# A change to a kernel

A Trainium2 kernel in raw Bass. Each change is traced through the code before it is run; then its result is given, and at the end why.

## The inputs

The reference program's inputs, by name, type and shape:

~~~text
L0_attn_hidden_states: float32 [1, 2048, 512]
L0_attn_q_w: float32 [512, 512]
L0_attn_q_b: float32 [512]
L0_attn_k_w: float32 [512, 512]
L0_attn_k_b: float32 [512]
L0_attn_v_w: float32 [512, 512]
L0_attn_v_b: float32 [512]
L0_attn_o_w: float32 [512, 512]
L0_attn_o_b: float32 [512]
L0_ffn_sw1: float32 [256, 512]
L0_ffn_swg: float32 [256, 512]
L0_ffn_sw2: float32 [512, 256]
L0_ffn_rw1: float32 [16, 256, 128]
L0_ffn_rwg: float32 [16, 256, 128]
L0_ffn_rw2: float32 [16, 128, 256]
L0_ffn_Wg: float32 [16, 512]
L0_ffn_Wdown: float32 [128, 512]
L0_ffn_Wup: float32 [512, 128]
L0_ffn_biases: float32 [16]
L1_attn_w_qkv: float32 [512, 1536]
L1_attn_w_out: float32 [512, 512]
L1_attn_q_gamma: float32 [32]
L1_attn_k_gamma: float32 [32]
L1_ffn_w_router: float32 [512]
L1_ffn_wq: float32 [512, 2048]
L1_ffn_bq: float32 [2048]
L1_ffn_wk: float32 [512, 1024]
L1_ffn_bk: float32 [1024]
L1_ffn_wv: float32 [512, 1024]
L1_ffn_bv: float32 [1024]
L1_ffn_wo: float32 [2048, 512]
L1_ffn_w_gate: float32 [512, 2048]
L1_ffn_w_up: float32 [512, 2048]
L1_ffn_w_down: float32 [2048, 512]
L1_ffn_ln1_w: float32 [512]
L1_ffn_ln2_w: float32 [512]
~~~

## The kernel

This version passes the check below. Parts that the changes do not touch are left out, as marked.

~~~python
from contextlib import ExitStack
import numpy as np
import concourse.bass as bass
from concourse import mybir
P = 128
F32 = mybir.dt.float32
F32R = mybir.dt.float32r
BF16 = mybir.dt.bfloat16
U32 = mybir.dt.uint32
I32 = mybir.dt.int32
ALU = mybir.AluOpType
ACT = mybir.ActivationFunctionType
AX = mybir.AxisListType.X
T = 2048
D = 512
NT = T // P
NC = D // P
TB = 512
NB = T // TB
BT = TB // P
BANK = 512
# ... lines 22 to 24 left out
H0, HD = 16, 32
# ... lines 26 to 32 left out
def raw(ap):
    return ap.bitcast(F32)
class Chain:
    def __init__(self, eng, sem):
        self.eng, self.sem, self.n = eng, sem, 0
# ... lines 38 to 41 left out
def mm3(pe, out, parts, start=True, stop=True, **kw):
    last = None
    for n, ((ah, al), (bh, bl)) in enumerate(parts):
        end = n == len(parts) - 1
        pe.matmul(out, ah, bh, start=start and n == 0, stop=False, **kw)
        pe.matmul(out, ah, bl, start=False, stop=False, **kw)
        last = pe.matmul(out, al, bh, start=False, stop=stop and end, **kw)
    return last
def mm32(pe, out, parts, start=True, stop=True, **kw):
    last = None
    for n, (a, b) in enumerate(parts):
        last = pe.matmul(out, a, b, start=start and n == 0, stop=stop and n == len(parts) - 1, **kw)
# ... lines 54 to 57 left out
    def sb(self, name, shape, dt=F32):
        return self.stack.enter_context(self.nc.sbuf_tensor(self.tag + name, shape, dt))
# ... lines 60 to 98 left out
class SplitWeights:
    def __init__(self, G, M, tag, jobs, cols=1024, ring=2, stage=None, first=0, held=0):
        self.ring, self.first, self.held = ring, first, held
        self.w_in = [G.sem(f"{tag}w_in{n}") for n in range(ring)]
        self.w_hi, self.w_lo = G.sem(tag + "w_hi"), G.sem(tag + "w_lo")
        self.pieces, self.upto = [], []
        for hi, lo, src in jobs:
            chunks, n = src.shape[1], src.shape[2]
            step = max(1, min(chunks, cols // n))
            for c in range(0, chunks, step):
                part = slice(c * n, (c + step) * n)
                self.pieces.append((hi[:, part], lo[:, part], src[:, c:c + step, :]))
            self.upto.append(len(self.pieces))
        self.stage = stage or M.sb(tag + "stage", [P, ring, max(p[0].shape[1] for p in self.pieces)])
    def at(self, n):
        return self.stage[:, (n + self.first) % self.ring, 0:self.pieces[n][0].shape[1]]
    def load(self, queue, first=0, end=None):
        for n in range(first, len(self.pieces) if end is None else end):
            src = self.pieces[n][2]
            if n >= self.ring:
                queue.wait_ge(self.w_lo, n - self.ring + 1)
            queue.dma_start(self.at(n).rearrange("p (c n) -> p c n", c=src.shape[1]), src
                            ).then_inc(self.w_in[n % self.ring], 16)
    def high(self, act, first=0, end=None):
        for n in range(first, len(self.pieces) if end is None else end):
            hi = self.pieces[n][0]
            if n >= self.held:
                act.wait_ge(self.w_in[n % self.ring], 16 * ((n - self.held) // self.ring + 1))
            act.activation(hi, self.at(n), ACT.Copy).then_inc(self.w_hi, 1)
    def low(self, dve, first=0, end=None):
        for n in range(first, len(self.pieces) if end is None else end):
            hi, lo = self.pieces[n][:2]
            dve.wait_ge(self.w_hi, n + 1)
            dve.tensor_tensor(lo, self.at(n), raw(hi), ALU.subtract).then_inc(self.w_lo, 1)
    def ready(self, pe, job):
        pe.wait_ge(self.w_lo, self.upto[job])
def stage_keys(nc, G, I, S, weights):
# ... lines 136 to 139 left out
    k_mm, v_mm, kx_ready, e_ready, r_ready = (G.sem("kv_" + n) for n in ("k_mm", "v_mm", "kx", "e", "r"))
# ... lines 141 to 144 left out
    G.wt_out = G.sem("kv_wtout")
# ... lines 146 to 151 left out
    with ExitStack() as stack:
        M = Memory(nc, stack, "kv_")
# ... lines 154 to 172 left out
        def x(t, c):
            cols = slice(t * P, (t + 1) * P)
            return xTh[:, c, cols], xTl[:, c, cols]
# ... lines 176 to 202 left out
            def transposes(t):
                pe.wait_ge(xn_ready, t + 1)
                if t >= 2:
                    pe.wait_ge(lo_ready, t - 1)
                for c in range(NC):
                    last = pe.transpose(pss[XT[t % 2]][:, c * P:(c + 1) * P],
                                        xn[:, t % RING, c * P:(c + 1) * P], G.ident[:, :])
                last.then_inc(xt_ready, 1)
# ... lines 211 to 268 left out
        def _(act):
# ... lines 270 to 279 left out
            def high(t):
                act.wait_ge(xt_ready, t + 1)
                act.activation(xTh[:, :, t * P:(t + 1) * P], turned(t), ACT.Copy).then_inc(hi_ready, 1)
# ... lines 283 to 328 left out
        def _(dve):
# ... lines 330 to 346 left out
            def low(t):
                dve.wait_ge(hi_ready, t + 1)
                cols = slice(t * P, (t + 1) * P)
                dve.tensor_tensor(xTl[:, :, cols], turned(t), raw(xTh[:, :, cols]), ALU.subtract).then_inc(lo_ready, 1)
# ... lines 351 to 389 left out
            for t in range(NT):
                dve.wait_ge(k_mm, t + 1)
# ... lines 392 to 415 left out
        G.sum_of = sum_of
# ... lines 417 to 424 left out
def stage_experts(nc, G, I, S):
    xl_mm, xl_hi, xl_lo = (G.sem("ex_" + n) for n in ("xl_mm", "xl_hi", "xl_lo"))
    w_in, wb_in = ([G.sem(f"ex_{n}{k}") for k in range(2)] for n in ("w_in", "wb_in"))
    w_hi, w_lo, g_mm, u_mm, rw_done = (G.sem("ex_" + n) for n in ("w_hi", "w_lo", "g_mm", "u_mm", "rw"))
# ... lines 429 to 434 left out
    with ExitStack() as stack:
        M = Memory(nc, stack, "ex_")
# ... lines 437 to 447 left out
        G.acc = acc
# ... lines 449 to 454 left out
        def _(sp):
            def load(e, par, early):
                if not early:
                    sp.wait_ge(w_lo, e - 1)
                sp.dma_start(ws[:, par, :], I["ew"][bass.ds(e, 1), :, :].rearrange("a p n -> (a p) n")
                             ).then_inc(w_in[par], 16)
                if not early:
                    sp.wait_ge(rw_done, (e - 1) * U)
                sp.dma_start(wb[:, par, :], S.wscr[bass.ds(e, 1), :].rearrange("a n -> (a n)").partition_broadcast(P)
                             ).then_inc(wb_in[par], 16)
# ... lines 465 to 471 left out
        def _(pe):
# ... lines 473 to 481 left out
            def gates(i, k):
                n = i * 2 * U + k
                par, b, half = where(k % (2 * U))
                if k % U == 0:
                    wait(pe, w_lo, i * 2 + k // U + 1)
# ... lines 487 to 491 left out
                mm3(pe, gate[k % 2][:, :], [(w(par, HID + half * P), xl(b))]).then_inc(g_mm, 1)
            def ups(i, k):
# ... lines 494 to 496 left out
                mm3(pe, up[k % 2][:, :], [(w(par, half * P), xl(b))]).then_inc(u_mm, 1)
# ... lines 498 to 518 left out
        def _(act):
            def latent(b):
                act.wait_ge(xl_mm, b + 1)
                act.activation(xlh[:, b * TB:(b + 1) * TB], acc[b][:, :], ACT.Copy).then_inc(xl_hi, 1)
            def split(i, e):
# ... lines 524 to 526 left out
                act.activation(wh[:, e % 2, :], ws[:, e % 2, :], ACT.Copy).then_inc(w_hi, 1)
# ... lines 528 to 532 left out
            def high(i, k):
                n = i * 2 * U + k
                act.wait_ge(h_done, n + 1)
                wait(act, down_done, n - RING + 1)
                act.activation(hh[:, k % RING, :], h[:, k % RING, :], ACT.Copy).then_inc(hh_done, 1)
# ... lines 538 to 554 left out
        def _(pool):
            def split(i, e):
                n = i * 2 + e
                pool.wait_ge(w_hi, n + 1)
                pool.tensor_tensor(wl[:, e % 2, :], ws[:, e % 2, :], raw(wh[:, e % 2, :]), ALU.subtract).then_inc(w_lo, 1)
            def low(i, k):
                n = i * 2 * U + k
                pool.wait_ge(hh_done, n + 1)
                wait(pool, down_done, n - RING + 1)
                pool.tensor_tensor(hl[:, k % RING, :], h[:, k % RING, :], raw(hh[:, k % RING, :]), ALU.subtract
                                   ).then_inc(hl_done, 1)
# ... lines 566 to 573 left out
        def _(dve):
# ... lines 575 to 580 left out
            for b in range(NB):
                cols = slice(b * TB, (b + 1) * TB)
                dve.wait_ge(xl_hi, b + 1)
                dve.tensor_tensor(xll[:, cols], acc[b][:, :], raw(xlh[:, cols]), ALU.subtract).then_inc(xl_lo, 1)
# ... lines 585 to 609 left out
def stage_attend0(nc, G, I):
    q_mm, e_done, r_done, qp_done, z_mm, zi_done, zs_mm, zs_sb, a_mm, at_done, link, b_in = (
        G.sem("at_" + n) for n in ("q_mm", "e", "r", "qp", "z_mm", "zi", "zs_mm", "zs_sb", "a_mm", "at", "link", "b_in"))
    n_done, nqb_done, qh_done, ql_done, kv_hi, kv_lo, pair_done, second_done = (
        G.sem("at_" + n) for n in ("n", "nqb", "qh", "ql", "kv_hi", "kv_lo", "pair", "second"))
    G.u_mm = G.sem("o0_u_mm")
    acc_hi, acc_lo = G.sem("at_acc_hi"), G.sem("at_acc_lo")
    with ExitStack() as stack:
        M = Memory(nc, stack, "at_")
        qh, ql = G.wqh, G.wql
        weights = SplitWeights(G, M, "o0s_", [
            (h[:, :], l[:, :], I[n + "T"].rearrange("(c p) n -> p c n", p=P))
            for n, (h, l) in (("sw1", G.sw["sw1"]), ("swg", G.sw["swg"]), ("o", (qh, ql)))], cols=D, ring=NC, stage=G.stage)
# ... lines 623 to 641 left out
        def _(sp):
            sp.dma_start(qb[:, :], I["q_b"]).then_inc(b_in, 16)
            weights.load(sp)
        @block.tensor
        def _(pe):
            def queries(b, groups):
                cols = slice(b * TB, (b + 1) * TB)
                for g in groups:
# ... lines 650 to 652 left out
                    mm3(pe, G.ps[4 + n % 2][:, :], [((qh[:, c * D + g * P:c * D + (g + 1) * P], ql[:, c * D + g * P:c * D + (g + 1) * P]),
                                                 (G.xTh[:, c, cols], G.xTl[:, c, cols])) for c in range(NC)]).then_inc(q_mm, 1)
# ... lines 655 to 670 left out
            def attend(b, groups):
                for g in groups:
# ... lines 673 to 683 left out
                    mm3(pe, value_bank(n), [((kvh[:, g, :], kvl[:, g, :]), feature(n))]).then_inc(a_mm, 1)
# ... lines 685 to 712 left out
        def _(act):
            for b in range(NB):
                act.activation(G.acch[:, b * TB:(b + 1) * TB], G.acc[b][:, :], ACT.Copy).then_inc(acc_hi, 1)
            act.wait_ge(b_in, 16)
            act.mul(nqb[:, :], qb[:, :], -1.0).then_inc(nqb_done, 1)
            act.wait_ge(nqb_done, 1)
            def high(n):
                act.wait_ge(qp_done, n + 1)
                wait(act, a_mm, n - NC + 1)
                act.activation(feature(n)[0], G.X[:, n, :], ACT.Copy).then_inc(qh_done, 1)
            def features(b):
                for g in range(NC):
# ... lines 725 to 727 left out
                    act.wait_ge(q_mm, n + 1)
# ... lines 729 to 735 left out
            for b in range(NB):
# ... lines 737 to 741 left out
                for g in range(NC):
# ... lines 743 to 747 left out
                    act.activation(zs[:, n % 2, :], G.ps[n % 2][:, :], ACT.Copy).then_inc(zs_sb, 1)
                if b < NB - 1:
                    if cuts[b] == shared:
                        act.wait_ge(q_mm, UN)
                    weights.high(act, cuts[b], cuts[b + 1])
        @block.gpsimd
        def _(pool):
# ... lines 755 to 762 left out
            pool.tensor_tensor(kvl[:, :, :], G.kvb[:, :, :], raw(kvh[:, :, :]), ALU.subtract).then_inc(kv_lo, 1)
# ... lines 764 to 776 left out
            for n in range(UN):
                pool.wait_ge(qh_done, n + 1)
                hi, lo = feature(n)
                pool.tensor_tensor(lo, G.X[:, n, :], raw(hi), ALU.subtract).then_inc(ql_done, 1)
        @block.vector
        def _(dve):
            chain = Chain(dve, link)
            for b in range(NB):
                cols = slice(b * TB, (b + 1) * TB)
                dve.wait_ge(acc_hi, b + 1)
                dve.tensor_tensor(G.accl[:, cols], G.acc[b][:, :], raw(G.acch[:, cols]), ALU.subtract).then_inc(acc_lo, 1)
# ... lines 788 to 794 left out
            for b in range(NB):
# ... lines 796 to 805 left out
                dve.scalar_tensor_tensor(zz[:, b % 2, :], raw(zh[:, :]), second[:, :], zi[:, :], ALU.mult, ALU.add
# ... lines 807 to 809 left out
                for g in range(NC):
                    n = b * NC + g
                    if b == NB - 1 and 1 <= g <= 2:
                        weights.low(dve, cuts[b] + g - 1, cuts[b] + g)
# ... lines 814 to 816 left out
                if b < NB - 1:
                    weights.low(dve, cuts[b], cuts[b + 1])
def stage_output0(nc, G, I, S):
    names = ("r", "t", "h", "hh", "hl", "ath", "atl", "o_mm", "x1")
# ... lines 821 to 827 stand in the diff
    RING = 4
    xn_stored = [G.sem(f"b_xn_stored{n}") for n in range(RING)]
    with ExitStack() as stack:
        M = Memory(nc, stack, "o0_")
        w = dict(G.sw, o=(G.wqh, G.wql))
        jobs = []
        for name, src, cols in (("sw2", "sw2T", 2 * D), ("up", "wupT", D)):
            w[name] = (M.sb(name + "h", [P, cols], F32R), M.sb(name + "l", [P, cols], F32R))
            jobs.append((w[name][0][:, :], w[name][1][:, :], I[src].rearrange("(c p) n -> p c n", p=P)))
        jobs.append((G.qw[:, 0, :], G.qw[:, 1, :], I["w_qkv"][:, 0:D].rearrange("(c p) n -> p c n", p=P)))
        weights = SplitWeights(G, M, "o0w_", jobs, cols=D, ring=NC, stage=G.stage)
        QUERIES = weights.upto[1]
        PIECES = weights.upto[2]
# ... lines 841 to 852 left out
        def split(b, g):
            cols = slice(b * TB, (b + 1) * TB)
# ... lines 855 to 858 left out
        def halves_at(b, k):
            if b == 0:
# ... lines 861 to 867 stand in the diff
        def _(sp):
            weights.load(sp, 0, NC)
            sp.dma_start(wr[:, :], I["w_router"].partition_broadcast(P)).then_inc(wr_in, 16)
            sp.dma_start(ob[:, :], I["o_b"].partition_broadcast(P)).then_inc(b_in, 16)
# ... lines 872 to 877 left out
                sp.wait_ge(res_ready, t + 1)
                sp.dma_start(S.r[t * P:(t + 1) * P, :], G.X[:, t, :]).then_inc(r_stored, 16)
# ... lines 880 to 886 stand in the diff
                if t >= 1:
                    store(t - 1)
                if 1 <= t < NT - 1:
# ... lines 890 to 899 stand in the diff
        @block.gpsimd
        def _(pool):
            pool.wait_ge(b_in, 16)
            def biased(t):
                pool.wait_ge(x_in[t % 2], 16 * (t // 2 + 1))
                pool.tensor_tensor(xr[:, t % 2, :], xr[:, t % 2, :], ob[:, :], ALU.add).then_inc(xb_done, 1)
# ... lines 906 to 917 left out
        def _(pe):
            def shared(b):
                cols = slice(b * TB, (b + 1) * TB)
# ... lines 921 to 928 left out
            def output(t):
# ... lines 930 to 943 left out
                mm3(pe, G.ps[4 + t % 2][:, :], parts, start=False).then_inc(o_mm, 1)
            def transposes(t):
                pe.wait_ge(xn_ready, t + 1)
                if t < 2:
                    pe.wait_ge(h_done, 3)
                wait(pe, lo_ready, t - 1)
                for c in range(NC):
                    last = pe.transpose(G.ps[6 + t % 2][:, c * P:(c + 1) * P], xn[:, t % RING, c * P:(c + 1) * P],
                                        G.ident[:, :])
                last.then_inc(xt_ready, 1)
            def queries(t):
# ... lines 955 to 958 left out
                mm3(pe, G.ps[2 * t], [((G.xTh[:, c, t * P:(t + 1) * P], G.xTl[:, c, t * P:(t + 1) * P]),
                                       (G.qw[:, 0, c * D:(c + 1) * D], G.qw[:, 1, c * D:(c + 1) * D]))
                                      for c in range(NC)]).then_inc(q_mm, 1)
# ... lines 962 to 976 left out
        def _(act):
# ... lines 978 to 983 left out
            def highs(n):
                b, half = n // 2, n % 2
                act.wait_ge(h_done, n + 1)
                wait(act, o_mm, (b - 1) * BT)
                act.activation(hsh[:, b % 2, half, :], r[n % 2], ACT.Copy).then_inc(hh_done, 1)
            def attended(b, groups):
                if groups:
                    act.wait_ge(u_mm, 4 * (b + 1))
                for g in groups:
                    act.activation(split(b, g)[0], G.X[:, b * NC + g, :], ACT.Copy).then_inc(ath_done, 1)
            def normal(t):
# ... lines 995 to 999 left out
                if t >= RING:
                    act.wait_ge(xn_stored[t % RING], 16 * (t // RING))
# ... lines 1002 to 1007 stand in the diff
                               ACT.Copy).then_inc(hi_ready, 1)
            rectified(0)
            rectified(1)
            attended(0, (0, 1))
            highs(0)
            attended(0, (2, 3))
            highs(1)
            rectified(2)
            weights.high(act, 0, QUERIES)
            highs(2)
            for t in range(NT):
                b, k = t // BT, t % BT
                if t >= 2:
# ... lines 1021 to 1038 stand in the diff
            def gated(n):
                dve.wait_ge(t_done, n + 1)
                dve.wait_ge(u_mm, 2 * n + 2)
                dve.tensor_tensor(r[n % 2], G.ps[gate_bank(n) + 1][:, :], r[n % 2], ALU.mult).then_inc(h_done, 1)
            def lows(n):
                b, half = n // 2, n % 2
                dve.wait_ge(hh_done, n + 1)
                dve.tensor_tensor(hsl[:, b % 2, half, :], r[n % 2], raw(hsh[:, b % 2, half, :]), ALU.subtract
                                  ).then_inc(hl_done, 1)
            def attended(b, groups):
                for g in groups:
                    dve.wait_ge(ath_done, b * NC + g + 1)
                    hi, lo = split(b, g)
                    dve.tensor_tensor(lo, G.X[:, b * NC + g, :], raw(hi), ALU.subtract).then_inc(atl_done, 1)
            def total(t):
                dve.wait_ge(o_mm, t + 1)
                dve.wait_ge(xb_done, t + 1)
# ... lines 1056 to 1063 left out
            def scales(t):
                s = slice(t % 2, t % 2 + 1)
# ... lines 1066 to 1069 left out
                                         ).then_inc(rstd_ready, 1)
            def low(t):
                dve.wait_ge(hi_ready, t + 1)
# ... lines 1073 to 1078 stand in the diff
                dve.wait_ge(xn_ready, t + 1)
                wait(dve, sc_done, t)
                dve.scalar_tensor_tensor(weighed[:, :], xn[:, t % RING, :], 1.0, wr[:, :], ALU.mult, ALU.mult,
# ... lines 1082 to 1084 left out
            attended(0, (0, 1))
            lows(0)
            attended(0, (2, 3))
            lows(1)
            gated(2)
            weights.low(dve, 0, QUERIES)
            lows(2)
            dve.memset(G.score[:, :], 0.0)
            for t in range(NT):
                b, k = t // BT, t % BT
                total(t)
                variance(t)
                if t >= 2:
                    low(t - 2)
# ... lines 1099 to 1117 stand in the diff
    q_mm, k_mm, v_mm, sq_done, ms_done, sd_done, rs_done, sum_done, t2_done, y_done, yt_mm, hh_done, hl_done, v_sb, link, tables, ones_done = (
        G.sem("qkv_" + n) for n in names)
    tab_in, first_in, score_mm, score_sb, score_out = (
        G.sem("qkv_" + n) for n in ("tab_in", "first_in", "score_mm", "score_sb", "score_out"))
    qk_out, v_out = ([G.lasting_sem(f"qkv_{n}{k}") for k in range(2)] for n in ("qk_out", "v_out"))
# ... lines 1123 to 1133 stand in the diff
        y, t1, t2 = (M.sb(n, [P, 2, D]) for n in ("y", "t1", "t2"))
# ... lines 1135 to 1140 stand in the diff
        def store_heads(queue, t, k):
            for part, turned in enumerate((yh, yl)):
                queue.dma_start(S.qk[k, part, :, t * P:(t + 1) * P].rearrange("(g p) t -> p g t", p=P),
                                raw(turned[:, t % 2, k, :, :])).then_inc(qk_out[t % 2], 16)
        block = stack.enter_context(nc.Block())
        @block.sync
        def _(sp):
            def first_pair(b):
                for k in range(2):
                    sp.wait_ge(qk_out[k], 64 * (2 * b + 2))
                cols = slice(b * TB, (b + 1) * TB)
                for dst, which in ((G.q0, 0), (G.k0, 1)):
                    for n, part in enumerate((0, which, 1 - which)):
                        sp.dma_start(raw(dst[n * HD:(n + 1) * HD, :, cols]),
                                     S.qk[which, part, 0:2 * HD, cols].rearrange("(h d) t -> d h t", h=2)
                                     ).then_inc(first_in, 16)
# ... lines 1157 to 1171 stand in the diff
                    store_heads(sp, t, k)
                if t == BT:
                    sp.wait_ge(score_sb, 1)
                    sp.dma_start(S.score.rearrange("(t p) -> t p", p=P), scores).then_inc(score_out, 16)
                if t in (0, 1):
                    store_values(t)
                if 3 <= t < NT - 1:
# ... lines 1179 to 1184 stand in the diff
        def _(pe):
            def x(t, c):
                cols = slice(t * P, (t + 1) * P)
                return G.xTh[:, c, cols], G.xTl[:, c, cols]
            def product(t, n, bank):
                return mm3(pe, G.ps[bank], [(x(t, c), (w[n][0][:, c * D:(c + 1) * D], w[n][1][:, c * D:(c + 1) * D]))
                                            for c in range(NC)])
            def transposes(t):
                for k in range(2):
                    pe.wait_ge(y_done, 2 * t + k + 1)
                    wait(pe, hl_done, 2 * (t - 1) + k + 1)
                    if t == 0 and k == 1:
                        pe.wait_ge(score_sb, 1)
                    for g in range(NC):
                        last = pe.transpose(G.ps[6 + k][:, g * P:(g + 1) * P], y[:, k, g * P:(g + 1) * P], G.ident[:, :])
                    last.then_inc(yt_mm, 1)
            def queries(t):
                if t >= 2:
                    pe.wait_ge(sum_done, 2 * (t - 2) + 1)
                    product(t, "q", 2 * (t % 2)).then_inc(q_mm, 1)
# ... lines 1205 to 1223 stand in the diff
                else:
                    product(t, "v", 4 + t % 2).then_inc(v_mm, 1)
# ... lines 1226 to 1234 left out
            for t in range(3, NT):
                queries(t)
                keys(t)
                transposes(t - 1)
# ... lines 1239 to 1246 stand in the diff
                for k in range(2):
                    act.wait_ge(yt_mm, 2 * t + k + 1)
                    if t >= 2:
                        act.wait_ge(qk_out[t % 2], 64 * (t // 2))
                    act.activation(yh[:, t % 2, k, :, :], G.ps[6 + k].rearrange("p (g n) -> p g n", g=NC),
                                   ACT.Copy).then_inc(hh_done, 1)
            def squares(t, k):
                if k == 1:
                    act.wait_ge(k_mm, t + 1)
                elif t >= 2:
                    act.wait_ge(q_mm, t - 1)
                wait(act, ms_done, t)
                act.activation(sq[:, k, :], G.ps[2 * (t % 2) + k], ACT.Square).then_inc(sq_done, 1)
            def root(t):
                act.wait_ge(ms_done, t + 1)
# ... lines 1262 to 1280 stand in the diff
            value(0)
            root(1)
            high(0)
# ... lines 1284 to 1287 left out
            high(1)
            for t in range(3, NT):
                squares(t, 0)
                squares(t, 1)
                root(t)
                high(t - 1)
# ... lines 1294 to 1301 stand in the diff
        @block.gpsimd
        def _(pool):
# ... lines 1304 to 1309 left out
            pool.memset(vs[:, :, :, HD:2 * HD], 1.0).then_inc(ones_done, 1)
            for t in range(NT):
                pool.wait_ge(rs_done, t + 1)
                for k in range(2):
                    pool.wait_ge(sum_done, 2 * t + k + 1)
                    wait(pool, yt_mm, 2 * (t - 1) + k + 1)
                    pool.tensor_tensor(y[:, k, :].rearrange("p (h d) -> p h d", h=H0),
                                       t2[:, k, :].rearrange("p (h d) -> p h d", h=H0),
                                       rs[:, t % 2, k, :].unsqueeze(2).to_broadcast([P, H0, HD]), ALU.mult).then_inc(y_done, 1)
                if t == NT // 2:
# ... lines 1320 to 1329 stand in the diff
                    dve.tensor_tensor(yl[:, t % 2, k, :, :], G.ps[6 + k].rearrange("p (g n) -> p g n", g=NC),
                                      raw(yh[:, t % 2, k, :, :]), ALU.subtract).then_inc(hl_done, 1)
            def means(t):
                dve.wait_ge(sq_done, 2 * (t + 1))
                chain.done(dve.reduce_sum(ms[:, :, :], sq[:, :, :].rearrange("p k (h d) -> p k h d", h=H0), axis=AX))
# ... lines 1335 to 1340 left out
            def turned(t, k):
                dve.wait_ge(sq_done, 2 * t + k + 1)
                wait(dve, y_done, 2 * (t - 1) + k + 1)
                q4 = G.ps[2 * (t % 2) + k].rearrange("p (h d) -> p h d", h=H0)
                r4 = t2[:, k, :].rearrange("p (h d) -> p h d", h=H0)
                half = HD // 2
                dve.tensor_tensor(t1[:, k, :].rearrange("p (h d) -> p h d", h=H0), q4,
                                  tab[:, k, 0, t, :].unsqueeze(1).to_broadcast([P, H0, HD]), ALU.mult)
                for m in range(2):
                    sin = tab[:, k, 1, t, m * half:(m + 1) * half].unsqueeze(1).to_broadcast([P, H0, half])
                    last = dve.tensor_tensor(r4[:, :, m * half:(m + 1) * half],
                                             q4[:, :, (1 - m) * half:(2 - m) * half], sin, ALU.mult)
                last.then_inc(t2_done, 1)
# ... lines 1354 to 1363 stand in the diff
                turned(t, 0)
                means(t)
                turned(t, 1)
                inverses(t)
                low(t - 1)
            low(NT - 1)
class Plan:
    def __init__(self, b):
# ... lines 1372 to 1376 left out
        for qt in range(q0, q1):
            first = max(0, qt - back)
            count = qt - first + 1
            pieces = max(-(-count // BT), 2 if count == BT else 1)
            cuts = [first + count * k // pieces for k in range(pieces + 1)]
# ... lines 1382 to 1391 left out
def stage_attend1(nc, G, I, S):
# ... lines 1393 to 1403 left out
    q_in, k_in, v_in = ([G.sem(f"l1_{n}{k}") for k in range(2)] for n in ("q_in", "k_in", "v_in"))
# ... lines 1405 to 1407 left out
    w_in, w_hi, w_lo, on, ohi = (G.sem("l1_" + n) for n in ("w_in", "w_hi", "w_lo", "on", "ohi"))
# ... lines 1409 to 1416 left out
    with ExitStack() as stack:
        M = Memory(nc, stack, "l1_")
# ... lines 1419 to 1430 left out
        order, before = M.sb("order", [P, SEL]), M.sb("before", [P, P])
# ... lines 1432 to 1442 left out
        def _(sp):
            def load(pair, par, early):
                if not early:
                    sp.wait_ge(av_mm, (pair - 1) * KEYS)
                rows = bass.ds(pair * 2 * HD, 2 * HD)
                for dst, which, sem in ((q, 0, q_in[par]), (k, 1, k_in[par])):
                    for n, part in enumerate((0, which, 1 - which)):
                        sp.dma_start(raw(dst[par][n * HD:(n + 1) * HD, :, :]),
                                     S.qk[which, part, rows, :].rearrange("(h d) t -> d h t", h=2)).then_inc(sem, 16)
                load_values(pair, par)
# ... lines 1453 to 1464 left out
            for n in range(2):
                sp.wait_ge(G.qk_out[n], 64 * NT // 2)
                sp.wait_ge(G.v_out[n], 16 * NT // 2)
# ... lines 1468 to 1554 left out
        def _(pe):
            def maximum(i, n):
# ... lines 1557 to 1562 left out
                if kind == "chunk":
                    _, _, _, m, c, k0, k1 = sequence[n]
                    if h == 0 and m == 0 and c == 0:
# ... lines 1566 to 1568 left out
                        elif b == 0:
                            pe.wait_ge(q_in[par], (i + par) * 48)
                            pe.wait_ge(k_in[par], (i + par) * 48)
# ... lines 1572 to 1660 left out
        def _(pool):
            for n in range(2):
                pool.wait_ge(G.v_out[n], 16 * NT // 2)
# ... lines 1664 to 1683 left out
            pool.memset(raw(k[1][K3:KM, :, :]), 1.0).then_inc(far_ones, 1)
# ... lines 1685 to 1692 left out
        def _(act):
# ... lines 1694 to 1704 left out
            def output(i, u):
# ... lines 1706 to 1709 left out
                act.activation(ob[:, b % 2, :], G.ps[4], ACT.Copy).then_inc(o_sb, 1)
            def i_at_least(i, u, n):
                return not isinstance(i, int) or i * 2 * NB + u >= n
            def rows(i, n):
                u, kind, h = sequence[n][:3]
                if kind == "rows":
                    par, b, _, _, no = unit(i, u)
                    act.wait_ge(mr_mm, no + 1)
                    for h in range(2):
                        act.activation(q[par][K3:KM, h, b * TB:(b + 1) * TB], G.ps[5 + n % MB][h * HD:h * HD + 2, :],
                                       ACT.Copy).then_inc(mr_sb, 1)
            for at in due(0, -1, False):
                rows(*at)
            def body(i, first, last):
                for u in range(2 * NB):
                    for j in range(0, len(plans[u % NB].keys), 2):
# ... lines 1726 to 1733 left out
                        if last and u == 2 * NB - 1 and j == len(plans[u % NB].keys) - 2:
                            for g in range(NC):
                                act.wait_ge(on, g + 1)
                                act.activation(G.out_oh[:, g, :], G.out_o[:, g, :], ACT.Copy).then_inc(ohi, 1)
                        if last and u == NB + 1 and j < 4:
# ... lines 1739 to 1741 left out
                            act.activation(G.out_wh[:, half], wraw[:, j:j + 2, :].rearrange("p c n -> p (c n)"),
                                           ACT.Copy).then_inc(w_hi, 1)
# ... lines 1744 to 1747 left out
        def _(dve):
            chain = Chain(dve, link)
            for n in range(2):
                dve.wait_ge(G.v_out[n], 16 * NT // 2)
# ... lines 1752 to 1774 left out
            def negate(i, u):
# ... lines 1776 to 1784 left out
                dve.tensor_tensor(rows[:, :, :, 1:2], nm[:, :, :].unsqueeze(3), raw(rows[:, :, :, 0:1]),
                                  ALU.subtract).then_inc(m_done, 1)
# ... lines 1787 to 1851 left out
class Routed:
# ... lines 1853 to 1863 left out
        self.b_in = [G.sem(f"ro_b_in{k}") for k in range(3)]
    def load_bias(self, queue, I, k):
        FQ, FK = NHQ * HDF, NHK * HDF
        a, name, n = ((FQ, "bk", FK), (0, "bq", FQ), (FQ + FK, "bv", FK))[k]
        queue.dma_start(self.bias[:, a:a + n], I[name].partition_broadcast(P)).then_inc(self.b_in[k], 16)
# ... lines 1869 to 1892 left out
def stage_output1(nc, G, I, S, R, out):
    ohi, olo, on, o_mm, res, link = (G.sem("o1_" + n) for n in ("hi", "lo", "on", "mm", "res", "link"))
# ... lines 1895 to 1900 left out
    with ExitStack() as stack:
        M = Memory(nc, stack, "o1_")
# ... lines 1903 to 1957 left out
        def _(act):
            def high(b, g):
                act.wait_ge(on, (b - 1) * NC + g + 1)
                if b >= 3:
                    act.wait_ge(o_mm, (b - 1) * BT)
                act.activation(oh[b][:, g, :], o[b][:, g, :], ACT.Copy).then_inc(ohi, 1)
# ... lines 1964 to 1972 left out
        def _(dve):
# ... lines 1974 to 1980 left out
            def low(b, g):
                dve.wait_ge(ohi, (b - 1) * NC + g + 1)
                dve.tensor_tensor(ol[b][:, g, :], o[b][:, g, :], raw(oh[b][:, g, :]), ALU.subtract).then_inc(olo, 1)
            dve.wait_ge(den_in, 16)
            dve.reciprocal(dn[:, :], dn[:, :]).then_inc(rden, 1)
            for t in range(NT):
# ... lines 1987 to 1994 left out
                dve.wait_ge(o_mm, t + 1)
# ... lines 1996 to 2000 left out
        def _(pe):
            for t in range(NT):
# ... lines 2003 to 2011 left out
                last.then_inc(o_mm, 1)
# ... lines 2013 to 2022 left out
def stage_routed(nc, G, I, R, out):
    names = ("qk_mm", "qb", "t1", "y", "yt_mm", "yt", "v_mm", "v", "link")
    qk_mm, qb_done, t1_done, y_done, yt_mm, yt_done, v_mm, v_done, link = (G.sem("ro_" + n) for n in names)
    b_in, hT_done = R.b_in, R.hT_done
# ... lines 2027 to 2035 left out
    with ExitStack() as stack:
        M = Memory(nc, stack, "ro_")
# ... lines 2038 to 2049 left out
        qb, t1, y = (M.sb(n, [P, 2, BANK]) for n in ("qb", "t1", "y"))
# ... lines 2051 to 2089 left out
            def transposes(n):
                pe.wait_ge(y_done, n + 1)
                wait(pe, yt_done, n - 1)
                for j in range(HB):
                    last = pe.transpose(G.ps[2 + n % 2][:, j * P:(j + 1) * P], y[:, n % 2, j * P:(j + 1) * P], G.ident[:, :])
                last.then_inc(yt_mm, 1)
# ... lines 2096 to 2168 left out
        def _(act):
            def rotated(n):
                w, off, u, m, dst = units[n]
                act.wait_ge(yt_mm, n + 1)
                act.activation(dst[:, u * HB:(u + 1) * HB, m * P:(m + 1) * P],
                               G.ps[2 + n % 2].rearrange("p (h n) -> p h n", h=HB), ACT.Copy).then_inc(yt_done, 1)
# ... lines 2175 to 2184 left out
            def spread(h):
                act.wait_ge(pt_mm, h + 1)
                wait(act, av_mm, h - 1)
                act.activation(pt[:, h % 2, :], G.ps[2 + h % 2][:, 0:3 * P], ACT.Copy).then_inc(pt_done, 1)
            def output(h):
                act.wait_ge(av_mm, h + 1)
                act.activation(oT[:, h, :], G.ps[4 + h % 2][:, 0:SEL], ACT.Copy).then_inc(o_done, 1)
# ... lines 2192 to 2207 left out
        def _(dve):
            chain = Chain(dve, link)
            dve.wait_ge(b_in[0], 16)
            for n, (w, off, u, m, dst) in enumerate(units):
                dve.wait_ge(qk_mm, n + 1)
                wait(dve, t1_done, n - 1)
                if w is wq and u == 0 and m == 0:
                    dve.wait_ge(b_in[1], 16)
# ... lines 2216 to 2228 left out
                dve.tensor_tensor(y[:, n % 2, :], y[:, n % 2, :], t1[:, n % 2, :], ALU.add).then_inc(y_done, 1)
            dve.wait_ge(b_in[2], 16)
# ... lines 2231 to 2267 left out
            dve.tensor_tensor(x1[:, :, :], x1[:, :, :], xs[:, :, :], ALU.subtract).then_inc(x1_done, 1)
# ... lines 2269 to 2286 left out
class Globals:
    def __init__(self, nc, stack):
        self.nc, self.stack = nc, stack
        M = Memory(nc, stack)
        self.banks = stack.enter_context(nc.psum_tensor("banks", [P, 8, BANK], F32))
        self.ps = [self.banks[:, i, :] for i in range(8)]
# ... lines 2293 to 2302 left out
    def sem(self, name):
        self.sems.append(self.nc.alloc_semaphore(name=name))
        return self.sems[-1]
    def lasting_sem(self, name):
        return self.nc.alloc_semaphore(name=name)
    def give_back_semaphores(self):
        self.nc.clear_and_free_semaphores(self.sems)
        self.nc.all_engine_barrier()
        self.sems = []
def program(nc, I, out):
    S = Scratch(nc)
    with ExitStack() as stack:
        G = Globals(nc, stack)
        stage_constants(nc, G)
        with ExitStack() as features:
# ... lines 2318 to 2322 left out
            with ExitStack() as keys:
# ... lines 2324 to 2328 left out
                weights = SplitWeights(G, MK, "kv_", [
                    (G.kvw[n][0], G.kvw[n][1], I[src].rearrange("(c p) n -> p c n", p=P))
                    for n, src in (("k", "kT"), ("v", "vT"), ("g", "wgT"), ("d", "wdT"))], ring=4)
# ... lines 2332 to 2337 stand in the diff
                latent.close()
                G.X = MX.sb("tokens", [P, NT, D])
                G.qw = ML.far("qw", [P, 2, NC * D], F32R)
                G.qw_at = nc.sbuf_top
                G.stage = ML.far("stage", [P, NC, D])
                G.stage_at = nc.sbuf_top
                G.sw = {n: tuple(G.qw[:, part, k * NC * HID:(k + 1) * NC * HID] for part in range(2))
# ... lines 2345 to 2347 left out
                G.give_back_semaphores()
            G.q0 = ML.far("q0", [P, 2, T], F32R)
            q0_at = nc.sbuf_top
# ... lines 2351 to 2357 stand in the diff
            G.out_o1 = Memory(nc, routed).sb("out_o1", [P, NC, TB])
            G.wqkv_in = G.sem("wqkv_in")
# ... lines 2360 to 2367 left out
            R = Routed(G, Memory(nc, routed))
# ... lines 2369 to 2423 left out
~~~

## The check

Each version is built for the chip and then run in the instruction-level simulator with its race detector on. The run must end, and the outputs must be finite and agree with the reference within bounds. A version can fail by a data race, a semaphore race, a deadlock, NaN or inf, wrong values, a read of memory that it has not written, or a refusal by the build. The simulator fills memory that was never written with NaN and refuses most reads of bytes that still belong to an earlier tile.

## Change 1, to the kernel above

~~~diff
--- before.py
+++ after.py
@@ -821,7 +821,8 @@
     r_done, t_done, h_done, hh_done, hl_done, ath_done, atl_done, o_mm, x1_done = (G.sem("o0_" + n) for n in names)
     u_mm = G.u_mm
     x_in = [G.sem(f"o0_x_in{n}") for n in range(2)]
-    xb_done, b_in, q_mm, k_in = (G.sem("o0_" + n) for n in ("xb", "b_in", "q_mm", "k_in"))
+    xb_done, b_in, q_mm, kh_done, kl_done = (G.sem("o0_" + n) for n in ("xb", "b_in", "q_mm", "kh", "kl"))
+    k_in = [G.sem(f"o0_k_in{c}") for c in range(NC)]
     var_ready, sd_ready, rstd_ready, xn_ready, xt_ready, hi_ready, lo_ready, res_ready, link = (
         G.sem("b_" + n) for n in ("var", "sd", "rstd", "xn", "xt", "hi", "lo", "res", "link"))
     wr_in, sc_done, r_stored = (G.sem("b_" + n) for n in ("wr_in", "sc", "r_stored"))
@@ -861,7 +862,7 @@
                 return [3] if k == 0 else []
             return [2 * (b + 1) + k] if b + 1 < NB and k < 2 else []
         def groups_at(b, k):
-            return ((), (0,), (1, 2), (3,))[k] if b + 1 < NB else ()
+            return ((0, 1), (2,), (3,), ())[k] if b + 1 < NB else ()
         def pieces_at(b, k):
             return [(QUERIES, QUERIES + 1), (QUERIES + 2,), (QUERIES + 3,), ()][k] if b == NB - 1 else ()
         @block.sync
@@ -880,7 +881,7 @@
             def key_weights(c):
                 n = PIECES + c
                 sp.wait_ge(weights.w_lo, n - NC + 1)
-                sp.dma_start(G.stage[:, n % NC, :], I["w_qkv"][c * P:(c + 1) * P, D:2 * D]).then_inc(k_in, 16)
+                sp.dma_start(G.stage[:, n % NC, :], I["w_qkv"][c * P:(c + 1) * P, D:2 * D]).then_inc(k_in[c], 16)
             load_x(0)
             load_x(1)
             for t in range(NT):
@@ -890,10 +891,10 @@
                     load_x(t + 1)
                 if t == 1:
                     weights.load(sp, NC, None)
-            for c in range(NC):
-                key_weights(c)
+                if t >= NT - 2:
+                    for c in ((0, 1, 2), (3,))[t - NT + 2]:
+                        key_weights(c)
             store(NT - 1)
-            sp.wait_ge(k_in, 16 * NC)
             sp.wait_ge(r_stored, NT * 16)
             for n in range(RING):
                 sp.wait_ge(xn_stored[n], 16 * len(range(n, NT, RING)))
@@ -1002,6 +1003,11 @@
                 act.wait_ge(rstd_ready, t + 1)
                 act.activation(xn[:, t % RING, :], G.X[:, t, :], ACT.Identity, bias=shift[:, t % 2:t % 2 + 1],
                                scale=rstd[:, t % 2:t % 2 + 1]).then_inc(xn_ready, 1)
+            def key_high(c):
+                act.wait_ge(k_in[c], 16)
+                if c == 0:
+                    act.wait_ge(o_mm, NT)
+                act.activation(G.acch[:, c * D:(c + 1) * D], G.stage[:, (PIECES + c) % NC, :], ACT.Copy).then_inc(kh_done, 1)
             def high(t):
                 act.wait_ge(xt_ready, t + 1)
                 act.activation(G.xTh[:, :, t * P:(t + 1) * P], G.ps[6 + t % 2].rearrange("p (c n) -> p c n", c=NC),
@@ -1021,18 +1027,17 @@
                     high(t - 2)
                 for n in halves_at(b, k):
                     rectified(n)
-                if k == BT - 1:
-                    attended(b + 1, groups_at(b, k))
                 normal(t)
                 for n in halves_at(b, k):
                     highs(n)
                 for n in pieces_at(b, k):
                     act.wait_ge(u_mm, 4 * NB)
                     weights.high(act, n, n + 1)
-                if k < BT - 1:
-                    attended(b + 1, groups_at(b, k))
+                attended(b + 1, groups_at(b, k))
             high(NT - 2)
             high(NT - 1)
+            for c in range(NC):
+                key_high(c)
         @block.vector
         def _(dve):
             chain = Chain(dve, link)
@@ -1073,6 +1078,11 @@
                 cols = slice(t * P, (t + 1) * P)
                 dve.tensor_tensor(G.xTl[:, :, cols], G.ps[6 + t % 2].rearrange("p (c n) -> p c n", c=NC),
                                   raw(G.xTh[:, :, cols]), ALU.subtract).then_inc(lo_ready, 1)
+            def key_low(c):
+                dve.wait_ge(kh_done, c + 1)
+                part = slice(c * D, (c + 1) * D)
+                dve.tensor_tensor(G.accl[:, part], G.stage[:, (PIECES + c) % NC, :], raw(G.acch[:, part]), ALU.subtract
+                                  ).then_inc(kl_done, 1)
             def score(t):
                 if t == 0:
                     dve.wait_ge(wr_in, 16)
@@ -1099,19 +1109,19 @@
                 for n in halves_at(b, k):
                     gated(n)
                 scales(t)
-                if k == BT - 1:
-                    attended(b + 1, groups_at(b, k))
                 if t >= 1:
                     score(t - 1)
                 for n in halves_at(b, k):
                     lows(n)
                 for n in pieces_at(b, k):
                     weights.low(dve, n, n + 1)
-                if k < BT - 1:
-                    attended(b + 1, groups_at(b, k))
+                attended(b + 1, groups_at(b, k))
             low(NT - 2)
             low(NT - 1)
+            for c in range(NC):
+                key_low(c)
             score(NT - 1)
+            dve.wait_ge(kl_done, NC)
             dve.wait_ge(sc_done, NT)
 def stage_qkv(nc, G, I, S):
     names = ("q_mm", "k_mm", "v_mm", "sq", "ms", "sd", "rs", "sum", "t2", "y", "yt_mm", "hh", "hl", "v_sb", "link", "tables", "ones")
@@ -1123,11 +1133,12 @@
     G.qk_out, G.v_out = qk_out, v_out
     with ExitStack() as stack:
         M = Memory(nc, stack, "qkv_")
+        assert nc.sbuf_base == G.acch_at
         w = {n: (M.sb(n + "h", [P, NC * D], F32R), M.sb(n + "l", [P, NC * D], F32R)) for n in "kv"}
         w["q"] = G.qw[:, 0, :], G.qw[:, 1, :]
         weights = SplitWeights(G, M, "qkvw_", [
             (w[n][0][:, :], w[n][1][:, :], I["w_qkv"][:, k * D:(k + 1) * D].rearrange("(c p) n -> p c n", p=P))
-            for k, n in ((1, "k"), (2, "v"))], cols=D, ring=NC, stage=G.stage, first=2 + 1 + NC, held=NC)
+            for k, n in ((2, "v"),)], cols=D, ring=NC, stage=G.stage)
         tab = M.sb("tab", [P, 2, 2, NT, HD])
         sq = M.sb("sq", [P, 2, D])
         ms, sd, rs = M.sb("ms", [P, 2, H0]), M.sb("sd", [P, 2, H0]), M.sb("rs", [P, 2, 2, H0])
@@ -1135,6 +1146,7 @@
         yh, yl = M.sb("yh", [P, 2, 2, NC, P], F32R), M.sb("yl", [P, 2, 2, NC, P], F32R)
         vs = M.sb("vs", [P, 2, H0, 2 * HD])
         scores = G.kvb[0:NT, 0, :]
+        vbuf = [vs[:, t % 2, :, :] for t in range(NT - 1)] + [t1[:, :, :].rearrange("p k (h d) -> p (k h) d", d=2 * HD)]
         gam = t2[:, 0, 0:4 * HD]
         gam4 = gam.rearrange("p (k m d) -> p k m d", k=2, m=2)
         cs = [t1[:, m, :].rearrange("p (t d) -> p t d", d=HD) for m in range(2)]
@@ -1157,15 +1169,14 @@
             def store_values(t):
                 sp.wait_ge(v_sb, t + 1)
                 sp.dma_start(S.v[:, :, t, :].rearrange("r p n -> p r n"),
-                             vs[:, t % 2, :, :].rearrange("p (r h) n -> p r (h n)", h=2)).then_inc(v_out[t % 2], 16)
+                             vbuf[t].rearrange("p (r h) n -> p r (h n)", h=2)).then_inc(v_out[t % 2], 16)
             for k, n in enumerate(("cos32", "sin32")):
                 sp.dma_start(cs[k], I[n].rearrange("(t p) d -> p t d", p=P)).then_inc(tab_in, 16)
             sp.dma_start(gam, I["gammas"].partition_broadcast(P)).then_inc(tab_in, 16)
-            weights.load(sp, NC, None)
+            weights.load(sp)
             for t in range(NT):
                 if t == NT - 1:
                     store_values(t - 1)
-                    store_values(t)
                 for k in range(2 if t < NT - 1 else 1):
                     if k == 0:
                         sp.wait_ge(hl_done, 2 * (t + 1) - (t == NT - 1))
@@ -1179,6 +1190,7 @@
                     store_values(t - 1)
                 if t % BT == 1 and t > BT:
                     first_pair(t // BT - 1)
+            store_values(NT - 1)
             sp.wait_ge(first_in, 96 * (NB - 1))
             sp.wait_ge(score_out, 16)
         @block.tensor
@@ -1205,19 +1217,12 @@
             def keys(t):
                 if t >= 2:
                     pe.wait_ge(sum_done, 2 * (t - 2) + 2)
-                if t == 0:
-                    for c in range(NC):
-                        pe.wait_ge(weights.w_lo, c + 1)
-                        last = mm3(pe, G.ps[1], [(x(0, c), (w["k"][0][:, c * D:(c + 1) * D], w["k"][1][:, c * D:(c + 1) * D]))],
-                                   start=c == 0, stop=c == NC - 1)
-                    last.then_inc(k_mm, 1)
-                else:
-                    product(t, "k", 2 * (t % 2) + 1).then_inc(k_mm, 1)
+                product(t, "k", 2 * (t % 2) + 1).then_inc(k_mm, 1)
             def values(t):
                 wait(pe, v_sb, t - 1)
                 if t == 0:
                     for c in range(NC):
-                        pe.wait_ge(weights.w_lo, NC + c + 1)
+                        pe.wait_ge(weights.w_lo, c + 1)
                         last = mm3(pe, G.ps[4], [(x(0, c), (w["v"][0][:, c * D:(c + 1) * D], w["v"][1][:, c * D:(c + 1) * D]))],
                                    start=c == 0, stop=c == NC - 1)
                     last.then_inc(v_mm, 1)
@@ -1239,8 +1244,8 @@
                 if t >= 4:
                     values(t - 2)
             values(NT - 2)
+            transposes(NT - 1)
             values(NT - 1)
-            transposes(NT - 1)
         @block.scalar
         def _(act):
             def high(t):
@@ -1262,19 +1267,19 @@
                 act.activation(sd[:, :, :], ms[:, :, :], ACT.Sqrt).then_inc(sd_done, 1)
             def value(t):
                 act.wait_ge(v_mm, t + 1)
-                if t >= 2:
+                if t == NT - 1:
+                    act.wait_ge(ones_done, 3)
+                elif t >= 2:
                     act.wait_ge(v_out[t % 2], 16 * (t // 2))
-                act.activation(vs[:, t % 2, :, 0:HD], G.ps[4 + t % 2].rearrange("p (h d) -> p h d", h=H0),
+                act.activation(vbuf[t][:, :, 0:HD], G.ps[4 + t % 2].rearrange("p (h d) -> p h d", h=H0),
                                ACT.Copy).then_inc(v_sb, 1)
-            weights.high(act, 0, NC)
             act.wait_ge(score_mm, 1)
             act.activation(scores, G.ps[7][0:NT, 0:P], ACT.Copy).then_inc(score_sb, 1)
             squares(0, 0)
-            weights.high(act, NC, NC + 2)
             squares(0, 1)
-            weights.high(act, NC + 2, NC + 3)
+            weights.high(act, 0, 2)
             root(0)
-            weights.high(act, NC + 3, 2 * NC)
+            weights.high(act, 2, NC)
             squares(1, 0)
             squares(1, 1)
             act.wait_ge(ones_done, 1)
@@ -1294,8 +1299,8 @@
                 if t >= 4:
                     value(t - 2)
             value(NT - 2)
+            high(NT - 1)
             value(NT - 1)
-            high(NT - 1)
             act.wait_ge(hh_done, 2 * NT)
             act.wait_ge(hl_done, 2 * NT)
             store_heads(act, NT - 1, 1)
@@ -1320,10 +1325,10 @@
                     pool.wait_ge(y_done, 2 * (t + 1))
                     pool.memset(raw(G.k0[3 * HD:3 * HD + 2, :, :]), 1.0).then_inc(ones_done, 1)
                     pool.wait_ge(ones_done, 2)
+            pool.memset(vbuf[NT - 1][:, :, HD:2 * HD], 1.0).then_inc(ones_done, 1)
         @block.vector
         def _(dve):
             chain = Chain(dve, link)
-            weights.low(dve, 0, NC + 2)
             def low(t):
                 for k in range(2):
                     dve.wait_ge(hh_done, 2 * t + k + 1)
@@ -1354,10 +1359,10 @@
                 dve.wait_ge(t2_done, 2 * t + k + 1)
                 dve.tensor_tensor(t2[:, k, :], t2[:, k, :], t1[:, k, :], ALU.add).then_inc(sum_done, 1)
             means(0)
-            weights.low(dve, NC + 2, NC + 3)
+            weights.low(dve, 0, 2)
             dve.wait_ge(tables, 2)
             turned(0, 0)
-            weights.low(dve, NC + 3, 2 * NC)
+            weights.low(dve, 2, NC)
             inverses(0)
             turned(0, 1)
             for t in range(1, NT):
@@ -2332,6 +2337,7 @@
                 stage_keys(nc, G, I, S, weights)
             with ExitStack() as tokens:
                 MX = Memory(nc, tokens)
+                G.acch_at = nc.sbuf_base
                 G.acch, G.accl = MX.sb("acch", [P, T], F32R), MX.sb("accl", [P, T], F32R)
                 G.wqh, G.wql = MX.sb("wqh", [P, NC * D], F32R), MX.sb("wql", [P, NC * D], F32R)
                 stage_experts(nc, G, I, S)
@@ -2351,7 +2357,6 @@
             G.k0 = ML.far("k0", [P, 2, T], F32R)
             k0_at = nc.sbuf_top
             stage_qkv(nc, G, I, S)
-        G.give_back_semaphores()
         with ExitStack() as routed:
             G.WA = Memory(nc, routed).sb("WA", [P, NC * (NHQ + 2 * NHK) * HDF])
             G.out_o1_at = nc.sbuf_base
~~~

### Trace

1. Hunks in diff order.
   - `stage_output0` semaphores: `k_in` becomes four; `kh_done` and `kl_done` are new.
   - `groups_at`: attended groups move from k=1,2,3 to k=0,1,2.
   - SP: `key_weights` moves into t=14 and t=15 and increments `k_in[c]`; the final `k_in` wait goes.
   - ACT: `key_high` writes `G.acch`; the attended calls merge into one place.
   - DVE: `key_low` writes `G.accl`, plus a final `kl_done` wait; attended calls merge.
   - `stage_qkv`: base assertion; split weights hold only "v", with ring slots from 0; `vbuf[15]` is `t1`; the last value store moves to the end.
   - PE: `keys(0)` is a plain product, `values(0)` waits on counts 1 to 4, and `transposes(15)` precedes `values(15)`.
   - ACT, Pool, DVE in qkv: reordered splits, value(15) into `t1`, a third `ones_done`.
   - `program`: `G.acch_at` is recorded; one `give_back_semaphores` goes.

2. Stage slots. The old `first=2 + 1 + NC` agrees with QUERIES=3 and PIECES=7: sw2 gives 2 pieces, up gives 1, q gives 4. `key_weights(c)` uses n=7,8,9,10, slots 3,0,1,2, and waits for `w_lo` >= 4,5,6,7. Slot 3 held piece 3, slot 0 piece 4, slot 1 piece 5, slot 2 piece 6. `low` reads the slot after `high` through `w_hi`, so `w_lo` covers both readers. The slots are free when overwritten.

3. Can SP stall at those waits? `pieces_at(3, k)` yields 3 and 4 at t=12, 5 at t=13, 6 at t=14. At t=14 SP needs `w_lo` 6, produced at t=13, and `load_x(15)` is already issued. At t=15 it needs 7, produced at t=14. Neither piece depends on a later SP instruction. No cycle.

4. DMA completion. Four key loads may be in flight together. The Trainium skill's DMA page warns that two DMAs sharing a semaphore let a partial count pass. Here each `k_in[c]` takes exactly one +16, and `act.wait_ge(k_in[c], 16)` needs all of it. That warning is met.

5. Who else uses `acch` and `accl` when `key_high(0)` writes? In the printed code they are the split latents written in attention. Their consumer in output0 lies in omitted lines 930-943, or in `shared`. Every output is counted by `o_mm`, and `act.wait_ge(o_mm, NT)` waits for all 16. `shared` for the last block feeds the h halves used by those outputs, so it is earlier too. `key_low` waits `kh_done`, which inherits this. Writes are disjoint columns c*512.

6. Do the values reach qkv? kh has NC*D = 2048 elements, and so has acch with T = 2048. The comprehension allocates kh, kl, vh, vl in that order, so kh matches acch and kl matches accl. `G.acch_at` is taken just before acch, and tokens has closed before qkv. `far` allocations such as q0 and k0 record `nc.sbuf_top`, the other end. The assertion `nc.sbuf_base == G.acch_at` would hold unless `latent` sits at the low end. It is closed while tokens remain above it, which a low stack would not take. Chunk c at c*D is what `product` reads. DVE ends with `wait_ge(kl_done, NC)`, so the low halves are complete before the stage ends.

7. Reuse of `G.stage` in qkv. `weights.load(sp)` issues all four without a wait, since n < ring. The previous readers `key_high` and `key_low` are complete by `kl_done` 4. With `held=0`, `high` waits `w_in[n]` >= 16 for each n. Correct.

8. Earlier attended groups. At (b, 0) ACT now waits `u_mm` >= 4(b+2) before going to t=4b+1. For b=1 that is 12, the products for n=4,5. ACT has just done `rectified(4)`, so `shared(2)` has begun on PE. Can n=5 need an ACT instruction after this wait? Its bank needs an earlier half's `h_done`; gated(3) ran at t=0 and gated(4) runs on DVE at t=4, before DVE's attended call. The exact PE order is in omitted lines 962-976; the printed interfaces show no cycle. For b=0, n=3 is rectified at k=0 and `u_mm` 8 follows directly. For b=3 the groups are empty.

9. Are split buffers overwritten too early? At (b,0) `normal(4b)` precedes attended, through `rstd_ready`; DVE's `total(4b)` waited `o_mm` 4b+1. All outputs of block b-1 are finished, enough even for two alternating slots. The readers of block b+1's inputs in `shared(b+1)` are covered by `u_mm`. DVE order also works: `lows` waits `highs`, then attended waits `ath_done`, matching ACT.

10. qkv startup. ACT runs squares(0,0), squares(0,1), high 0 and 1, root(0), high 2 and 3. DVE runs means(0), low 0 and 1, turned(0,0), low 2 and 3, inverses(0). root(0) needs `ms_done` from means(0), which comes before low; inverses needs `sd_done` from root(0). `squares(0,1)` needs `k_mm` 1, now independent of splits. `values(0)` waits `w_lo` 1,2,3,4. No cycle, and no early weight read.

11. `vbuf[15]`: t1 is [P,2,512]; d=64 gives k=2, h=8, hence [P,16,64], equal to one vs slot. DVE reads t1 last in the add incrementing `sum_done`. Pool's t=15 trip waits `sum_done` 31 and 32, then memsets columns 32:64 as `ones_done` 3. ACT waits for 3 before writing columns 0:32. Increments one and two are separated from the third by `pool.wait_ge(ones_done, 2)`. Could ACT use t1 while DVE still needs it? The 32 count closes that.

12. Tail. PE does values(14), transposes(15), values(15). transposes(15) waits `y_done` 31,32 and `hl_done` 29,30; values(15) waits `v_sb` 14. ACT does value(14), high(15), value(15); high(15) waits `qk_out[1]` 448 = 7*64, issued by t=13. SP stores value 14, then heads, then `store_values(NT - 1)` after `v_sb` 16. All matched.

13. The final store now reads t1 after the block. `v_out[1]` gets 8*16 = 128, exactly 16*NT//2. In attend1, SP, Pool and DVE wait both `v_out` semaphores. ACT output depends on DVE's negated maxima or on SP loads in the printed paths. Omitted initial ACT lines could matter but show nothing.

14. Removing give-back removes clearing and one barrier. qkv and later stages use separate names, while `qk_out` and `v_out` are lasting. The cost is more live semaphores: attend0, output0 and qkv hold about 100 together. The skill gives 256 per core; the later total cannot be formed from printed lines. Earlier stage boundaries such as attend0 to output0 show no barrier in between beyond the block.

15. No printed line yields a fault. The riskiest new access is the key-weight write into `acch`, ordered by `o_mm` 16 and carried by the address assertion. The `t1` value buffer is next, closed by `ones_done` 3. Residual risks are the semaphore total and hidden PE order. The forecast is a pass.

Verdict before the run: it passes the check (chance of passing: 80 in 100).

### Result

The version read memory that it had not written, or went out of bounds.

~~~text
RuntimeError: Attempt to read data for sbuf tensor qkv_kh (id: 112) accessed memory that's potentially conflicting with
  - acch (line 59, 
~~~

## Trying a fix

The message names a read of `qkv_kh`, id 112, whose bytes conflict with `acch`, allocated through line 59; the text is cut there. `key_high` writes the high key weights through `G.acch`, and `key_low` writes the low ones through `G.accl`. Then `tokens` closes and frees both, and `stage_qkv` allocates new tensors `kh` and `kl` at the same address. The change leaves "k" out of the split jobs, so nothing writes these new tensors. The first `product(t, "k", ...)` reads bytes that belong to `acch`. Step 6 checked address and size, not ownership. A repair can let the written tensors live until the key products and read through them. Allocating both on `features` does that and keeps the layout; `kl` needs the same cure.

~~~diff
--- before.py
+++ after.py
@@ -1134,6 +1134,5 @@
     with ExitStack() as stack:
         M = Memory(nc, stack, "qkv_")
-        assert nc.sbuf_base == G.acch_at
-        w = {n: (M.sb(n + "h", [P, NC * D], F32R), M.sb(n + "l", [P, NC * D], F32R)) for n in "kv"}
+        w = {"k": (G.acch, G.accl), "v": (M.sb("vh", [P, NC * D], F32R), M.sb("vl", [P, NC * D], F32R))}
         w["q"] = G.qw[:, 0, :], G.qw[:, 1, :]
         weights = SplitWeights(G, M, "qkvw_", [
@@ -2337,7 +2336,6 @@
                 stage_keys(nc, G, I, S, weights)
             with ExitStack() as tokens:
-                MX = Memory(nc, tokens)
-                G.acch_at = nc.sbuf_base
-                G.acch, G.accl = MX.sb("acch", [P, T], F32R), MX.sb("accl", [P, T], F32R)
+                MX, MF = Memory(nc, tokens), Memory(nc, features)
+                G.acch, G.accl = MF.sb("acch", [P, T], F32R), MF.sb("accl", [P, T], F32R)
                 G.wqh, G.wql = MX.sb("wqh", [P, NC * D], F32R), MX.sb("wql", [P, NC * D], F32R)
                 stage_experts(nc, G, I, S)
~~~

The tensors that `key_high` and `key_low` write are now the ones `product` reads, and they stay allocated through `stage_qkv`. They take the 4096 columns that `kh` and `kl` took, so the space total is unchanged, and the address assertion has no purpose left. The new risk is the release order on `features`, which has left-out lines. A later fault in the `t1` store or the removed barrier may also have been hidden, since the run stopped before it. A pass is likely. Chance of passing: 77 in 100.

The patched version passed the check.

The run confirms that reading "k" through `G.acch` and `G.accl`, kept on `features`, satisfies the check; the patched version was not run on a chip. The printed allocation order gives the key halves the same place and size as before, so the patch quiets the check without moving data. It gives up the change's address assertion, and no printed order or overlap. Its expectation about release order on `features` rested on left-out lines.

## Why change 1 failed

The rule comes from the check as stated: most reads of bytes that still belong to an earlier tile are refused, and nothing in it excuses an equal address and size. Before the change, `weights.high` and `weights.low` wrote "k" inside `stage_qkv`, through the very tensors that `product` read, so writer and reader shared one owner.

On a chip, the assertion `nc.sbuf_base == G.acch_at`, equal sizes and the `kl_done` wait indicate that the right bytes would be read; only the checker objects. That is not run.

The trace in hindsight. Step 6 went wrong. It asked "Do the values reach qkv?" and answered by address: "kh has NC*D = 2048 elements, and so has acch with T = 2048." It assumed that equal addresses make the data readable under a new name. Both the check's text and the hunk that deletes "k" from the qkv jobs were printed. Step 10's "no early weight read" holds as a statement about order; it does not ask whose bytes `keys(0)` reads. Step 15 is false where it says "No printed line yields a fault": it ranked the write into `acch` as the riskiest access, took the address assertion as enough for it, and did not name the read under the new name.

Step 14 is false where it says that `stage_attend0`, `stage_output0` and `stage_qkv` "hold about 100 together". The printed names do add up to 103 (29, 42 and 32), but not all are live at once. `stage_output0` reads `G.wqh`, which lives in `tokens`, so its call stands before the printed `G.give_back_semaphores()` that ends the `tokens` block, and `stage_qkv` comes after it. The removed call therefore leaves only semaphores taken after that point live, among them 28 of the 32 of `stage_qkv`; the other four are lasting ones. The later total stays open. Its closing remark on barriers rests on no printed line. The patched version passes with the same semaphores and the same removed `give_back_semaphores`, so neither fails the check.

To carry over. When a change hands data from one stage to the next by placing a new tensor over the old address, check that the read goes through the handle that wrote the bytes; an address assertion and matching sizes do not satisfy a simulator that tracks which tensor owns them.
